# A change to a kernel

A Trainium2 kernel in raw Bass. Each change is traced through the code before it is run; then its result is given, and at the end why.

## The inputs

From the reference program:

~~~python
kernel_name = 'mk_perceiver_d2_seqx_r8_306e96'
~~~

The reference program's inputs, by name, type and shape:

~~~text
x: float32 [64, 32, 256]
ctx_2048: float32 [64, 257, 256]
itok_BxS_0_1023: int32 [64, 32]
mask_Bx1xSxS_fk0: float32 [64, 1, 32, 32]
L0_xattn_Wq: float32 [256, 256]
L0_xattn_Wk: float32 [256, 256]
L0_xattn_Wv: float32 [256, 256]
L0_xattn_Wo: float32 [256, 256]
L0_xattn_gate: float32 [1, 32, 1, 1]
L0_attn_Wq: float32 [256, 256]
L0_attn_bq: float32 [256]
L0_attn_Wk: float32 [256, 256]
L0_attn_bk: float32 [256]
L0_attn_Wv: float32 [256, 256]
L0_attn_bv: float32 [256]
L0_attn_Wo: float32 [256, 256]
L0_attn_bo: float32 [256]
L0_ffn_w1: float32 [1024, 256]
L0_ffn_g1: float32 [256]
L0_ffn_w2: float32 [1024, 256]
L0_ffn_g2: float32 [256]
L0_ffn_w3: float32 [256, 1024]
L0_ffn_g3: float32 [1024]
L1_xattn_W_kvc: float32 [256, 64]
L1_xattn_W_dq: float32 [256, 96]
L1_xattn_W_uq: float32 [96, 2048]
L1_xattn_W_qr: float32 [96, 1024]
L1_xattn_W_uk: float32 [64, 2048]
L1_xattn_W_kr: float32 [64, 64]
L1_xattn_W_uv: float32 [64, 2048]
L1_xattn_W_o: float32 [2048, 256]
L1_attn_Wq: float32 [256, 256]
L1_attn_bq: float32 [256]
L1_attn_Wk: float32 [256, 256]
L1_attn_bk: float32 [256]
L1_attn_Wv: float32 [256, 256]
L1_attn_bv: float32 [256]
L1_attn_Wo: float32 [256, 256]
L1_attn_bo: float32 [256]
L1_attn_truth_gate: float32 [1]
L1_attn_balance_gate: float32 [1]
L1_attn_order_gate: float32 [1]
L1_attn_justice_gate: float32 [1]
L1_attn_harmony_gate: float32 [1]
L1_ffn_router_w: float32 [8, 256]
L1_ffn_gate_w: float32 [8, 512, 256]
L1_ffn_up_w: float32 [8, 512, 256]
L1_ffn_down_w: float32 [8, 256, 512]
~~~

## The kernel

This version passes the check below. Parts that the changes do not touch are left out, as marked.

~~~python
from collections import namedtuple
from contextlib import ExitStack
import numpy as np
import concourse.bass as bass
from concourse import mybir
F32 = mybir.dt.float32
BF16 = mybir.dt.bfloat16
I32 = mybir.dt.int32
F16 = mybir.dt.float16
ALU = mybir.AluOpType
ACT = mybir.ActivationFunctionType
AX = mybir.AxisListType
P = 128
HID = 256
KT = HID // P
B = 64
S = 32
NT = B * S // P
BT = P // S
# ... lines 20 to 23 left out
MAGIC = 12582912.0
FMIN = float(np.finfo(np.float32).min)
# ... lines 26 to 29 left out
NE, IE = 8, 512
KVC, QC, R = 64, 96, 64
NH1 = 16
# ... lines 33 to 38 stand in the diff
MARK = 1536.0
MAGIC_MARK = MAGIC + 0x4200
class Signal:
    def __init__(self, sem, per, base=0):
        self.sem, self.per, self.base = sem, per, base
    def at(self, turn, count):
        return turn * self.per + (count + self.base)
class Chain:
    def __init__(self, sem, per):
        self.sem, self.per = sem, per
        self.turn, self.n = 0, 0
    def at(self, turn):
        self.turn, self.n = turn, 0
    def link(self, eng, ins):
        self.n += 1
        ins.then_inc(self.sem, 1)
        eng.wait_ge(self.sem, self.turn * self.per + self.n)
    def end(self):
        assert self.n == self.per, (str(self.sem), self.n, self.per)
def spread(ap, axis, n):
    v = ap.unsqueeze(axis)
    shape = list(v.shape)
    shape[axis] = n
    return v.to_broadcast(shape)
def build(nc, d, out):
# ... lines 64 to 67 left out
    def shared(name, per, turns):
        sem, base = risen[name] if name in risen else (root.enter_context(nc.semaphore(name)), 0)
        risen[name] = (sem, base + per * turns)
        return Signal(sem, per, base)
    def chain(name, per):
        return Chain(root.enter_context(nc.semaphore(name)), per)
    def keep(name, shape, dt=F32):
        return root.enter_context(nc.sbuf_tensor(name, shape, dt))
    ps = root.enter_context(nc.psum_tensor("ps", [P, 8, 512], F32))
# ... lines 77 to 102 left out
    def norm_vector(dve, n):
# ... lines 104 to 109 left out
        dve.reciprocal(rstd_all[:, :], std_all[:, :]).then_inc(rstd_ready.sem, 1)
# ... lines 111 to 114 left out
    def normed(dve, dst, t):
        return dve.tensor_scalar(dst, x_all[:, t, :], mv_all[:, t, 0:1], rstd_all[:, bass.ds(t, 1)],
                                 ALU.subtract, ALU.mult)
    x_link = chain("x_link", 1)
# ... lines 119 to 122 left out
    class Shelf:
        def __init__(self, start):
            self.top = start
        def put(self, name, shape, dt=F32):
# ... lines 127 to 133 stand in the diff
    phases = []
    def phase(make):
        with ExitStack() as mem:
            def sb(name, shape, dt=F32):
                return mem.enter_context(nc.sbuf_tensor(name, shape, dt))
# ... lines 139 to 148 left out
    def adapter_attention(sb):
# ... lines 150 to 162 left out
        xn = sb("a_xn", [P, 2, HID])
        xnT = sb("a_xnT", [P, 2, KT, P])
# ... lines 165 to 193 left out
        xn_ready, xT_psum, xT_ready = shared("xn_ready", 1, NT), shared("xT_psum", 1, NT), shared("xT_ready", 1, NT)
        qk_psum, rope_done = shared("qk_psum", 1, NT), signal("a_rope_done")
# ... lines 196 to 203 left out
        score_psum, max_ready, self_out = shared("score_psum", 4, B), shared("max_ready", 4, B), signal("a_self_out", 4)
# ... lines 205 to 218 left out
        def rows(g):
            return slice(S * (g % HA), S * (g % HA) + S)
        def sp(eng):
# ... lines 222 to 230 left out
            for b in range(B):
# ... lines 232 to 234 left out
                for r in range(HA):
                    own_rows = v_self[at:at + S, b // BT, :].rearrange("p (m r e) -> p m r e", m=KT, r=HA)
                    eng.dma_start(vbd[j][rows(r), :, rows(r)], own_rows[:, :, r, :]).then_inc(vb_loaded[j].sem, 16)
# ... lines 238 to 243 left out
        def pool(eng):
# ... lines 245 to 248 left out
            def copies(b, j, first=False):
# ... lines 250 to 253 left out
                eng.tensor_tensor(qbd[j][:, :, :, :], spread(q_all[:, :, cols], 2, HA),
                                  spread(spread(hmask[:, :], 1, KT), 3, S), ALU.mult).then_inc(self_copied.sem, 1)
            def shares(b, j):
# ... lines 257 to 259 left out
                eng.tensor_tensor(ra[j][:, :, :, :], spread(spread(rr[j][:, 0, :], 2, HA), 3, D0),
                                  spread(spread(own[:, :], 1, G0), 3, D0), ALU.mult).then_inc(ra_ready.sem, 1)
                eng.wait_ge(ra_ready.sem, ra_ready.at(b, 1))
                eng.tensor_tensor(pra[j][:, :, :, :], ra[j][:, :, :, :],
                                  spread(spread(pr[j][:, :, 2 * P], 2, HA), 3, D0), ALU.mult).then_inc(pra_ready.sem, 1)
# ... lines 265 to 276 left out
        def scalar(act):
# ... lines 278 to 280 left out
            def input_out(t, j):
                act.wait_ge(xT_psum.sem, xT_psum.at(t, 1))
                act.activation(xnT[:, j, :, :], ps[:, 0, 0:HID].rearrange("p (k c) -> p k c", k=KT),
                               ACT.Copy).then_inc(xT_ready.sem, 1)
            def self_values(t, j):
                act.wait_ge(vs_psum.sem, vs_psum.at(t, 1))
                act.activation(v_self[:, t, :], ps[:, VS_BANK[j], 0:HID], ACT.Copy).then_inc(vs_ready.sem, 1)
# ... lines 288 to 369 left out
        def vector(dve):
# ... lines 371 to 382 left out
            def rotate(t, j):
# ... lines 384 to 388 left out
                half = D0 // 2
# ... lines 390 to 491 left out
        def tensor(pe):
# ... lines 493 to 500 left out
            def turn_x(t, j):
                pe.wait_ge(xn_ready.sem, xn_ready.at(t, 1))
                pe.wait_ge(xT_ready.sem, xT_ready.at(t, 0))
                for k in range(KT):
                    ins = pe.transpose(ps[:, 0, k * P:k * P + P], xn[:, j, k * P:k * P + P], ident[:, :])
                ins.then_inc(xT_psum.sem, 1)
# ... lines 507 to 686 left out
    def self_attention(sb):
        n = 1
        NH, DH = 4, 64
        wqk, wv, wo, bqk, bvT, bo, same = b_wqk, b_wv, b_wo, b_bqk, b_bvT, b_bo, b_same
        yb = sb("b_yb", [P, HID])
        xn = sb("b_xn", [P, HID])
        xnT = sb("b_xnT", [P, KT, P])
# ... lines 694 to 703 left out
        xn_ready, xT_psum, xT_ready = shared("xn_ready", 1, NT), shared("xT_psum", 1, NT), shared("xT_ready", 1, NT)
        qk_psum, qk_ready, v_psum, v_ready = (shared("qk_psum", 1, NT), shared("qk_ready", 4, NT), shared("both_self_sub_v_psum", 1, NT),
                                              shared("both_self_exp_v_ready", 1, NT))
        s_psum, sub_done, exp_done, p_ready = (shared("s_psum", 1, NT), shared("both_ratio_ready_sub_done_r2_done", 1, NT), shared("both_scaled_exp_done_z_half", 1, NT),
                                               shared("both_ra_ready_p_ready_z_ready", 1, NT))
        pT_psum, pT_ready, o_psum, o_ready, y_psum = (shared("pT_psum", 1, NT), shared("pT_ready", 1, NT), shared("o_psum", 1, NT),
                                                      shared("both_st_psum_o_ready_kn_out", 1, NT), shared("y_psum", 1, NT))
        link = chain("b_link", 4)
        def sp(eng):
            for j in range(3):
# ... lines 714 to 720 stand in the diff
            eng.wait_ge(yb_ready.sem, yb_ready.at(0, 1))
            for t in range(NT):
                eng.wait_ge(xn_ready.sem, xn_ready.at(t, 1))
                eng.tensor_tensor(x_all[:, t, :], x_all[:, t, :], yb[:, :], ALU.add).then_inc(xb_done.sem, 1)
        def scalar(act):
# ... lines 726 to 732 left out
            def queries_out(t):
                act.wait_ge(qk_psum.sem, qk_psum.at(t, 1))
                act.wait_ge(s_psum.sem, s_psum.at(t, 0))
# ... lines 736 to 738 left out
            def values_out(t):
# ... lines 740 to 742 left out
                act.activation(v[t % 2][:, :], ps[:, 2, 0:HID], ACT.Copy).then_inc(v_ready.sem, 1)
            def absolute(m, half):
                if half == 0:
                    act.wait_ge(c_w_loaded[m].sem, c_w_loaded[m].at(1, 0))
                if m or half:
                    act.wait_ge(c_abs_sum.sem, c_abs_sum.at(0, 2 * m + half))
                act.activation(c_abs[:, :], c_wf[m][:, half * FF:half * FF + FF], ACT.Abs,
                               accum_out=c_asum[:, 2 * m + half:2 * m + half + 1]).then_inc(c_abs_sum.sem, 1)
            def exps(t):
                act.wait_ge(sub_done.sem, sub_done.at(t, 1))
                act.activation(sc[:, :, :], sc[:, :, :], ACT.Exp).then_inc(exp_done.sem, 1)
            def step(t):
                act.wait_ge(pT_psum.sem, pT_psum.at(t, 1))
# ... lines 756 to 779 left out
        def vector(dve):
            dve.wait_ge(w_loaded.sem, w_loaded.at(1, 0))
            norm_vector(dve, n)
            def front(t):
                dve.wait_ge(xT_psum.sem, xT_psum.at(t, 0))
                normed(dve, xn[:, :], t).then_inc(xn_ready.sem, 1)
            def softmax(t, first=False):
                if not first:
                    dve.wait_ge(pT_psum.sem, pT_psum.at(t, 0))
                dve.wait_ge(s_psum.sem, s_psum.at(t, 1))
# ... lines 790 to 818 left out
            def ternary(m, half):
                cols = slice(half * FF, half * FF + FF)
                dve.wait_ge(c_scale_ready.sem, c_scale_ready.at(m, 3))
                if m or half:
                    dve.wait_ge(c_wt_ready.sem, c_wt_ready.at(0, 2 * m + half))
                dve.tensor_scalar(c_neg[:, :], c_wf[m][:, cols], c_ws[:, 6, m:m + 1], None, ALU.is_lt)\
                    .then_inc(c_neg_done.sem, 1)
                dve.wait_ge(c_neg_done.sem, c_neg_done.at(0, 2 * m + half + 1))
                dve.scalar_tensor_tensor(c_wt[:, m, cols], c_wf[m][:, cols], c_ws[:, 1, m:m + 1], c_neg[:, :], ALU.is_gt,
                                         ALU.subtract).then_inc(c_wt_ready.sem, 1)
# ... lines 829 to 843 left out
        def tensor(pe):
            pe.wait_ge(w_loaded.sem, w_loaded.at(1, 0))
            def turn(t):
                pe.wait_ge(xn_ready.sem, xn_ready.at(t, 1))
# ... lines 848 to 850 left out
            def queries(t):
# ... lines 852 to 858 left out
                ins.then_inc(qk_psum.sem, 1)
# ... lines 860 to 865 left out
            def scores(t):
# ... lines 867 to 872 left out
                ins.then_inc(s_psum.sem, 1)
            def turn_weights(t):
# ... lines 875 to 877 left out
                ins.then_inc(pT_psum.sem, 1)
# ... lines 879 to 957 left out
    def ternary_ffn(sb):
# ... lines 959 to 965 left out
        am = [sb(f"c_am{j}", [P, 2]) for j in range(2)]
# ... lines 967 to 985 left out
        link, tlink = chain("c_link", 3), chain("c_tlink", 4)
# ... lines 987 to 1079 left out
        def vector(dve):
# ... lines 1081 to 1100 left out
            def largest(t, j):
                link.at(t)
                dve.wait_ge(xg_ready.sem, xg_ready.at(t, 1))
                link.link(dve, dve.tensor_reduce(am[j][:, :], xg[:, :, :], AX.X, ALU.max, apply_absolute_value=True))
# ... lines 1105 to 1144 left out
            def rounded(t):
# ... lines 1146 to 1182 left out
        def tensor(pe):
# ... lines 1184 to 1220 left out
            def fold(i):
# ... lines 1222 to 1237 left out
                elif i >= 7:
                    for a in (2 * (i - 7), 2 * (i - 7) + 1):
                        for r in range(2):
                            half = slice(64 * r, 64 * r + 64)
# ... lines 1242 to 1276 left out
    def latent_attention(sb):
# ... lines 1278 to 1281 left out
        xn = sb("d_xn", [P, 2, HID])
        xnT = sb("d_xnT", [P, 2, KT, P])
# ... lines 1284 to 1303 left out
        xn_ready, xT_psum, xT_ready = shared("xn_ready", 1, NT), shared("xT_psum", 1, NT), shared("xT_ready", 1, NT)
# ... lines 1305 to 1310 left out
        score_psum, masked, max_ready, exp_done = (shared("score_psum", 2, B), signal("d_masked", 4),
                                                   shared("max_ready", 2, B), shared("exp_done", 2, B))
# ... lines 1313 to 1363 left out
        def steps(eng, step, written_out=False):
# ... lines 1365 to 1582 left out
        def tensor(pe):
            pe.wait_ge(w_loaded.sem, w_loaded.at(1, 0))
            pe.wait_ge(d_fold_out.sem, d_fold_out.at(1, 0))
            def turn_x(t, j):
                pe.wait_ge(xn_ready.sem, xn_ready.at(t, 1))
                pe.wait_ge(xT_ready.sem, xT_ready.at(t, 0))
                for k in range(KT):
                    ins = pe.transpose(ps[:, 0, k * P:k * P + P], xn[:, j, k * P:k * P + P], ident[:, :])
                ins.then_inc(xT_psum.sem, 1)
# ... lines 1592 to 1715 left out
    def gated_attention(sb):
        n = 4
        D = 16
        NH = NH1
# ... lines 1720 to 1737 left out
        xn = sb("e_xn", [P, HID])
        xnT = sb("e_xnT", [P, KT, P])
# ... lines 1740 to 1758 left out
        half = sb("e_half", [P, NH])
# ... lines 1760 to 1764 left out
        glink, link = chain("e_glink", 3), chain("e_link", 12)
        xn_ready, xT_psum, xT_ready = shared("xn_ready", 1, NT), shared("xT_psum", 1, NT), shared("xT_ready", 1, NT)
        qk_psum, qk_ready = shared("qk_psum", 1, NT), shared("qk_ready", 3 * KT, NT)
# ... lines 1768 to 1770 left out
        s_psum, kn_psum, sc_ready = shared("s_psum", 2, NT), shared("k_psum", 1, NT), shared("both_nhT_ready_sc_ready", 1, NT)
# ... lines 1772 to 1777 left out
        pT_psum, pT_ready, o_psum = shared("pT_psum", 1, NT), shared("pT_ready", 1, NT), shared("o_psum", 1, NT)
# ... lines 1779 to 1823 left out
        def scalar(act):
# ... lines 1825 to 1829 left out
            def turned(t):
                act.wait_ge(xT_psum.sem, xT_psum.at(t, 1))
                act.activation(xnT[:, :, :], ps[:, X_BANK, 0:HID].rearrange("p (k c) -> p k c", k=KT), ACT.Copy)\
                    .then_inc(xT_ready.sem, 1)
# ... lines 1834 to 1896 left out
        def vector(dve):
# ... lines 1898 to 1928 left out
            def step(t, prev=True, more=True, more2=True):
# ... lines 1930 to 1968 left out
                dve.tensor_tensor(f[:, :, :], tt[:, :, :], spread(rc[:, LOW, :], 2, S), ALU.add).then_inc(exp_in.sem, 1)
# ... lines 1970 to 1979 left out
        def tensor(pe):
# ... lines 1981 to 1985 left out
            def turn_x(t):
                pe.wait_ge(xn_ready.sem, xn_ready.at(t, 1))
                for k in range(KT):
                    ins = pe.transpose(ps[:, X_BANK, k * P:k * P + P], xn[:, k * P:k * P + P], ident[:, :])
                ins.then_inc(xT_psum.sem, 1)
            def project(t):
# ... lines 1992 to 1998 left out
                ins.then_inc(qk_psum.sem, 1)
# ... lines 2000 to 2008 left out
            def score(t, half):
# ... lines 2010 to 2016 left out
                ins.then_inc(s_psum.sem, 1)
                if half == 0:
                    pe.wait_ge(s_psum.sem, s_psum.at(t, 1))
# ... lines 2020 to 2028 left out
            def turn_p(t):
# ... lines 2030 to 2033 left out
                ins.then_inc(pT_psum.sem, 1)
# ... lines 2035 to 2097 left out
    def experts(sb):
        n = 5
        IK = IE // P
        TOP_K = 2
        EPS = 1e-5
        SETS = TILES // 2
        wt = f_wt
        wr = sb("f_wr", [P, KT, NE])
        lower = sb("f_lower", [P, NE, NE])
# ... lines 2107 to 2113 stand in the diff
        xn_low = xn[:, :, :].bitcast(F16)
        xnT = [sb(f"f_xnT{j}", [P, 2, KT, P]) for j in range(2)]
        am = sb("f_am", [P, NT])
        xs = sb("f_xs", [P, NT])
        xi = sb("f_xi", [P, NT])
        xs3 = sb("f_xs3", [P, NT])
        rows = sb("f_rows", [P, 2, NT, ROW], I32)
        rows_h = rows[:, :, :, :].bitcast(F16)
        rows_f = rows[:, :, :, :].bitcast(F32)
        top = sb("f_top", [P, NT])
        lg = sb("f_lg", [P, NT, NE])
        ex = sb("f_ex", [P, NT, NE])
        tot = sb("f_tot", [P, NT])
        prob = sb("f_prob", [P, NT, NE])
        gt = sb("f_gt", [P, NT, NE, NE])
        eq = sb("f_eq", [P, NT, NE, NE])
        rank = sb("f_rank", [P, NT, NE])
        chosen16 = sb("f_chosen16", [P, NT, NE], BF16)
        pick = sb("f_pick", [P, 2, NT, NE])
        picked = sb("f_picked", [P, 2, NT, NE])
        got = sb("f_got", [P, 4, 2, NT])
        counts16 = sb("f_counts16", [P, P], BF16)
        ct = sb("f_ct", [P, NE])
        before = sb("f_before", [P, NE, NE])
        first = sb("f_first", [P, NE])
        slot = sb("f_slot", [P, NT, NE])
        index = sb("f_index", [P, 2, NT], I32)
# ... lines 2141 to 2146 stand in the diff
        rg = [sb(f"f_rg{j}", [P, IE]) for j in range(2)]
        rg2 = [sb(f"f_rg2{j}", [P, IE]) for j in range(2)]
        act_ = [sb(f"f_act{j}", [P, 2, IE]) for j in range(2)]
        ams = [sb(f"f_ams{j}", [P, 5, 2]) for j in range(4)]
        nh = [sb(f"f_nh{j}", [P, 2, IE]) for j in range(2)]
        nhT = [sb(f"f_nhT{j}", [P, 2, IK, P], BF16) for j in range(2)]
        ys = [sb(f"f_ys{j}", [P, 2, HID]) for j in range(2)]
# ... lines 2154 to 2171 stand in the diff
        max_done, size_done, nh_done = signal("f_max_done"), signal("f_size_done"), signal("f_nh_done")
        hT_psum, hT_ready, y_psum = signal("f_hT_psum"), signal("f_hT_ready"), shared("y_psum", 1, SETS)
        y_even, y_odd = signal("f_y_even"), signal("f_y_odd")
# ... lines 2175 to 2185 stand in the diff
                if u >= 4:
# ... lines 2187 to 2194 stand in the diff
                eng.dma_start(yab[:, t, :, :], y_store[:, :].rearrange("(s t p) c -> p t s c", s=2, p=P)[:, t, :, :])\
                    .then_inc(y_back[t // 4].sem, 16)
# ... lines 2197 to 2199 left out
        def pool(eng):
            eng.memset(magic_mark[:, :], MAGIC_MARK).then_inc(consts_ready.sem, 1)
# ... lines 2202 to 2219 stand in the diff
                for k in range(2):
                    eng.indirect_dma_start(y_store[:, :],
                                           bass.IndirectOffsetOnAxis(tile_in[u % HELD][:, k, ROW - 1:ROW], 0),
                                           ys[u % 2][:, k, :], None, bounds_check=2 * B * S - 1, oob_is_err=False)\
                        .then_inc(y_sent[u % 2].sem, 16)
        def scalar(act):
            norm_scalar(act, n)
            act.wait_ge(consts_ready.sem, consts_ready.at(1, 0))
            def turned(q):
                act.wait_ge(xT_psum.sem, xT_psum.at(q, 1))
                if q >= 2:
                    act.wait_ge(lg_psum.sem, lg_psum.at(q - 2, 1))
                act.activation(xnT[q % 2][:, :, :, :].rearrange("p t k c -> p (t k c)"), ps[:, q % 2, :], ACT.Copy)\
                    .then_inc(xT_ready.sem, 1)
            def rounds(t):
# ... lines 2235 to 2258 stand in the diff
                    act.wait_ge(up_psum.sem, up_psum.at(u - 1, 0))
                act.activation(nxT[u % 2][:, :, :, :].rearrange("p t k c -> p (t k c)"), psh[:, 0, 0:4 * P],
# ... lines 2261 to 2293 left out
        def vector(dve):
            norm_vector(dve, n)
            w3 = f_ws[:, 0, :].rearrange("p (e k) -> p e k", k=3)
            ec_link.link(dve, dve.tensor_tensor(ec[:, 0, :], w3[:, :, 0], w3[:, :, 0], ALU.mult))
            ec_link.link(dve, dve.tensor_tensor(ec[:, 0, :], ec[:, 0, :], w3[:, :, 1], ALU.mult))
            ec_link.link(dve, dve.tensor_scalar(ec[:, 1, :], w3[:, :, 2], 1.0 / 127.0, None, ALU.mult))
            ec_link.end()
            def largest(q):
# ... lines 2302 to 2370 stand in the diff
                    dve.wait_ge(sq_done.sem, sq_done.at(u, k + 1))
                    if k == 0 and u >= 2:
# ... lines 2373 to 2375 left out
            def scales(u):
                a = ams[u % 4]
                factors = tile_in[u % HELD][:, :, :].bitcast(F32)
# ... lines 2379 to 2420 left out
        def tensor(pe):
            pe.wait_ge(tables_in.sem, tables_in.at(1, 0))
            def turn_x(q):
                pe.wait_ge(xn_ready.sem, xn_ready.at(2 * q + 2, 0))
                if q >= 2:
                    pe.wait_ge(xT_ready.sem, xT_ready.at(q - 1, 0))
                for k in range(2):
                    for c in range(KT):
                        at = (k * KT + c) * P
                        ins = pe.transpose(ps[:, q % 2, at:at + P], xn[:, 2 * q + k, c * P:c * P + P], ident[:, :])
                ins.then_inc(xT_psum.sem, 1)
            def route(q):
                pe.wait_ge(xT_ready.sem, xT_ready.at(q, 1))
                for k in range(2):
                    at = (2 * q + k) * NE
                    for c in range(KT):
# ... lines 2437 to 2459 stand in the diff
                for k in range(2):
                    for c in range(KT):
# ... lines 2462 to 2485 left out
            def down(u, both):
# ... lines 2487 to 2490 left out
                for k in range(2):
                    for c in range(IK):
                        ins = pe.matmul(ps[:, (7, 1)[k], 0:HID], lhsT=nhT[u % 2][:, k, c, :],
                                        rhs=wt[:, bass.ds(both[k] + 2, 1), c * HID:c * HID + HID], start=(c == 0),
# ... lines 2495 to 2501 stand in the diff
                        for k in range(2)]
            experts_of = {0: owners(0)}
            for u in range(SETS + 2):
                if u < SETS:
                    up(u, 0, experts_of[u][0])
                    up(u, 1, experts_of[u][1])
                if u + 1 < SETS:
# ... lines 2509 to 2536 left out
    def _(act):
        act.wait_ge(const_loaded.sem, const_loaded.at(1, 0))
        act.activation(ident16[:, :], ident[:, :], ACT.Copy).then_inc(ident16_ready.sem, 1)
        act.activation(identh[:, :], ident[:, :], ACT.Copy).then_inc(ident16_ready.sem, 1)
# ... lines 2541 to 2556 left out
def tables():
# ... lines 2558 to 2568 left out
    half = R // 2
    inv = 1.0 / 10000.0 ** (np.arange(half, dtype=np.float32) / half)
    for name, length in (("d_krope", LC), ("d_qrope", S)):
        ang = (np.arange(length, dtype=np.float32)[:, None] * inv).T
        c, s = np.cos(ang), np.sin(ang)
        flat = np.ones((KVC, length), np.float32)
        t[name] = np.stack([np.concatenate([flat, c, c]), np.concatenate([0 * flat, s, -s])], 1)
    t["e_head"] = (p // S)[:, None] == np.arange(BT)[None, :]
    t["e_odd"] = (p % S // 16)[:, None] == np.arange(2)[None, :]
    t["e_bonus"] = np.broadcast_to(np.arange(S) / S * 0.05, (P, S))
    t["f_lower"] = np.broadcast_to(np.tril(np.ones((NE, NE)), -1), (P, NE, NE))
# ... lines 2580 to 2586 stand in the diff
    n = {k: np.asarray(v) for k, v in i.items()}
    def rows(w, p=P):
        return w.reshape(-1, p, w.shape[-1]).transpose(1, 0, 2)
# ... lines 2590 to 2592 left out
    o["a_wqk"] = np.stack([rows(wq), rows(wk)], 1)
    o["a_wv"] = rows(n["L0_xattn_Wv"])
    o["a_wo"] = rows(n["L0_xattn_Wo"])
# ... lines 2596 to 2615 left out
    at = np.arange(HID).reshape(KT, BT, 2, 16)
    packed = (16 * (4 * (at // 32 % BT) + 2 * (at // P) + at // 16 % 2) + at % 16).reshape(-1)
# ... lines 2618 to 2647 left out
~~~

## The check

Each version is built for the chip and then run in the instruction-level simulator with its race detector on. The run must end, and the outputs must be finite and agree with the reference within bounds. A version can fail by a data race, a semaphore race, a deadlock, NaN or inf, wrong values, a read of memory that it has not written, or a refusal by the build. The simulator fills memory that was never written with NaN and refuses most reads of bytes that still belong to an earlier tile. The race detector takes semaphore waits and drains, with what follows from them, as order. Queue order serves between TensorE's matmuls and transposes, except in the row-tile case below; on another engine it does not order a compute instruction's write after an earlier compute instruction's read, whatever the distance. It also counts as data races, when nothing orders them, two engines on one PSUM bank and 32-partition quadrant, reads included; two matmuls from different row tiles of one tiling mode into one bank and quadrant; and two Pool instructions in which different Q7 cores both read or both write the same 16 partitions, the cores being counted from each operand's start partition. A wait on an engine's compute instruction covers its earlier compute instructions. Most reads of SBUF or PSUM bytes last written under another tensor's name are refused, padding included.

## Change 1, to the kernel above

~~~diff
--- before.py
+++ after.py
@@ -33,6 +33,8 @@
 G1 = NH1 // HA
 LAYERS = 6
 TILES = 40
+REGION = 16
+STORED = 8 * REGION + 8
 ROW = HID // 2 + 4
 NOWHERE = 1 << 14
 PACK = 512.0
@@ -127,7 +129,7 @@
             at, width = self.top, 2 if dt == BF16 else 4
             self.top = at + (int(np.prod(shape[1:])) * width + 31) // 32 * 32
             return nc.alloc_sbuf_tensor_at(name, shape, dt, offset=at)
-    row_store = nc.dram_tensor("f_row_store", [TILES * P, ROW], I32)
+    row_store = nc.dram_tensor("f_row_store", [STORED * P, ROW], I32)
     y_store = nc.dram_tensor("f_y_store", [2 * B * S, HID], F32)
     f_goes = keep("f_goes", [P, 2, NT], I32)
     blank_stored = signal("f_blank_stored", 16)
@@ -714,7 +716,7 @@
                 eng.dma_start(c_wf[j][:, :], d["c_w"][:, j, :]).then_inc(c_w_loaded[j].sem, 16)
             eng.dma_start(c_g12[:, :, :], d["c_g12"].partition_broadcast(P)).then_inc(c_g12_loaded.sem, 16)
             eng.dma_start(c_g3[:, :], d["c_g3"].partition_broadcast(P)).then_inc(c_g3_loaded.sem, 16)
-            eng.dma_start(row_store[:, :].rearrange("(k p) c -> p k c", p=P), spread(d["f_blank"], 1, TILES))\
+            eng.dma_start(row_store[:, :].rearrange("(k p) c -> p k c", p=P), spread(d["f_blank"], 1, STORED))\
                 .then_inc(blank_stored.sem, 16)
         ABS_AT, MEAN_AT, TERNARY_AT = 4, 6, 8
         def pool(eng):
@@ -2107,7 +2109,7 @@
         place = sb("f_place", [P, P + P + NE])
         place16 = sb("f_place16", [P, P + P + NE], BF16)
         ones16 = sb("f_ones16", [P, P], BF16)
-        numbers = sb("f_numbers", [P, TILES])
+        numbers = sb("f_numbers", [P, TILES + NE])
         magic_mark = sb("f_magic_mark", [P, 1])
         ec = sb("f_ec", [P, 2, NE])
         xn = sb("f_xn", [P, NT, HID])
@@ -2141,6 +2143,9 @@
         ended = sb("f_ended", [P, TILES, NE - 1])
         owner = sb("f_owner", [P, TILES])
         owner_i = sb("f_owner_i", [P, TILES], I32)
+        spare = sb("f_spare", [P, NE])
+        at_tile = sb("f_at_tile", [P, TILES])
+        at_tile_i = sb("f_at_tile_i", [P, TILES], I32)
         HELD = 6
         tile_in = [sb(f"f_tile_in{j}", [P, 2, ROW], I32) for j in range(HELD)]
         nxT = [sb(f"f_nxT{j}", [P, 2, KT, P], BF16) for j in range(2)]
@@ -2154,18 +2159,18 @@
         yab = sb("f_yab", [P, NT, 2, HID])
         tables_in = shared("w_loaded", 16 * 5, 1)
         consts_ready, place_ready = shared("both_scaled_exp_done_z_half", 2, 1), shared("qk_ready", 1, 1)
-        ec_link, size_link = chain("f_ec_link", 3), chain("f_size_link", 6)
-        route_link, size_link2 = chain("f_route_link", 26), chain("f_size_link2", 3)
+        ec_link, size_link = chain("f_ec_link", 3), chain("f_size_link", 12)
+        route_link, size_link2 = chain("f_route_link", 92), chain("f_size_link2", 3)
         xn_ready, xT_psum, xT_ready = shared("xn_ready", 1, NT), shared("xT_psum", 1, 8), shared("xT_ready", 1, 8)
-        lg_psum, am_ready, size_ready = shared("qk_psum", 1, 8), shared("max_ready", 1, 8), shared("both_ms_done_dif_done", 1, 2)
+        lg_psum, am_ready, size_ready = shared("qk_psum", 1, 8), shared("max_ready", 1, 8), shared("both_ms_done_dif_done", 1, 4)
         rounded, copied, marked = shared("ot_ready", 1, NT), shared("pT_ready", 1, NT), shared("oT_ready", 1, 1)
-        lg_in, lg_exp, chosen_ready = (shared("both_nh_ready_ln_in", 1, 1), shared("both_nhT_psum_ln_done", 1, 1),
-                                       shared("both_ra_ready_p_ready_z_ready", 1, 1))
-        count_psum, count_ready, place_psum = shared("s_psum", 1, 1), shared("both_nhT_ready_sc_ready", 1, 1), shared("pT_psum", 1, 1)
-        index_ready, owner_ready, scales_ready = (shared("both_hs_in_u_done_nxf_ready", 1, 1), shared("both_h_ready_exp_done", 1, 1),
-                                                  shared("both_hs_done_kn_ready_kf_ready", 1, 2))
+        lg_in, lg_exp, chosen_ready = (shared("both_nh_ready_ln_in", 1, 4), shared("both_nhT_psum_ln_done", 1, 4),
+                                       shared("both_ra_ready_p_ready_z_ready", 1, 4))
+        count_psum, count_ready, place_psum = shared("s_psum", 1, 4), shared("both_nhT_ready_sc_ready", 1, 4), shared("pT_psum", 1, 4)
+        index_ready, owner_ready, scales_ready = (shared("both_hs_in_u_done_nxf_ready", 1, 4), shared("both_h_ready_exp_done", 3, 1),
+                                                  shared("both_hs_done_kn_ready_kf_ready", 1, 4))
         rows_out = signal("f_rows_out", 16)
-        tile_loaded = [shared(name, 16, SETS // 4) for name in ("ctx_loaded0", "ctx_loaded1", "vb_loaded0", "vb_loaded1")]
+        tile_loaded = [shared(name, 32, SETS // 4) for name in ("ctx_loaded0", "ctx_loaded1", "vb_loaded0", "vb_loaded1")]
         nxT_psum, nxT_ready = shared("nxT_psum", 1, SETS), shared("nxT_ready", 1, SETS)
         up_psum = shared("both_up_psum_t_done", 2, SETS)
         rg_done, sq_done, a_done = signal("f_rg_done", 2), signal("f_sq_done", 2), signal("f_a_done", 2)
@@ -2175,11 +2180,13 @@
         y_sent = [signal(f"f_y_sent{j}", 32) for j in range(2)]
         y_back = [shared(f"c_w_loaded{j}", 16, 4) for j in range(3)] + [shared("c_g3_loaded", 16, 4)]
         one_added, x_final = shared("v_out", 1, NT), signal("f_x_final")
-        QB = 4
+        GROUPS, GT = 4, 4
         def sp(eng):
             for dst, name in ((wr, "f_wr"), (lower, "f_lower"), (place, "f_place"), (numbers, "f_numbers"),
                               (f_goes, "f_goes")):
                 eng.dma_start(dst[:], d[name]).then_inc(tables_in.sem, 16)
+            stored = row_store[:, :].rearrange("(n p) c -> p n c", p=P)
+            eng.wait_ge(owner_ready.sem, owner_ready.at(0, 3))
             eng.wait_ge(rows_out.sem, rows_out.at(2 * NT, 0))
             for u in range(SETS):
                 j = u % HELD
@@ -2187,8 +2194,10 @@
                     eng.wait_ge(tile_loaded[u % 4].sem, tile_loaded[u % 4].at(u // 4, 0))
                 if u >= HELD:
                     eng.wait_ge(y_sent[u % 2].sem, y_sent[u % 2].at((u - HELD) // 2 + 1, 0))
-                eng.dma_start(tile_in[j][:, :, :], row_store[2 * u * P:2 * (u + 1) * P, :].rearrange("(k p) c -> p k c", k=2))\
-                    .then_inc(tile_loaded[u % 4].sem, 16)
+                for k in range(2):
+                    place_of = eng.value_load(at_tile_i[0:1, 2 * u + k:2 * u + k + 1], min_val=0, max_val=STORED - 1)
+                    eng.dma_start(tile_in[j][:, k:k + 1, :], stored[:, bass.ds(place_of, 1), :])\
+                        .then_inc(tile_loaded[u % 4].sem, 16)
             for j in range(2):
                 eng.wait_ge(y_sent[j].sem, y_sent[j].at(SETS // 2, 0))
             for t in range(NT):
@@ -2202,18 +2211,16 @@
             eng.memset(ones16[:, :], 1.0).then_inc(consts_ready.sem, 1)
             eng.wait_ge(tables_in.sem, tables_in.at(1, 0))
             eng.tensor_copy(rows[:, :, :, ROW - 2:ROW], spread(f_goes[:, :, :], 3, 2)).then_inc(marked.sem, 1)
-            for t in range(NT):
-                eng.wait_ge(rounded.sem, rounded.at(t, 1))
-                eng.tensor_copy(rows_h[:, :, t, 0:HID], spread(xn_low[:, t, 0:2 * HID:2], 1, 2)).then_inc(copied.sem, 1)
             eng.wait_ge(marked.sem, marked.at(0, 1))
-            eng.wait_ge(copied.sem, copied.at(NT, 0))
             eng.wait_ge(blank_stored.sem, blank_stored.at(1, 0))
-            eng.wait_ge(scales_ready.sem, scales_ready.at(0, 2))
-            eng.wait_ge(index_ready.sem, index_ready.at(0, 1))
-            for s in range(2):
-                for t in range(NT):
-                    eng.indirect_dma_start(row_store[:, :], bass.IndirectOffsetOnAxis(index[:, s, t:t + 1], 0),
-                                           rows[:, s, t, :], None).then_inc(rows_out.sem, 16)
+            for g in range(GROUPS):
+                eng.wait_ge(copied.sem, copied.at(GT * g + GT, 0))
+                eng.wait_ge(scales_ready.sem, scales_ready.at(g, 1))
+                eng.wait_ge(index_ready.sem, index_ready.at(g, 1))
+                for s in range(2):
+                    for t in range(GT * g, GT * g + GT):
+                        eng.indirect_dma_start(row_store[:, :], bass.IndirectOffsetOnAxis(index[:, s, t:t + 1], 0),
+                                               rows[:, s, t, :], None).then_inc(rows_out.sem, 16)
             for u in range(SETS):
                 eng.wait_ge(y_even.sem, y_even.at(u, 1))
                 eng.wait_ge(y_odd.sem, y_odd.at(u, 1))
@@ -2235,24 +2242,33 @@
                 act.wait_ge(xT_psum.sem, xT_psum.at(t // 2, 1))
                 act.activation(xn[:, t, :], xn[:, t, :], ACT.Identity, bias=magic_mark[:, 0:1],
                                scale=xi[:, t:t + 1]).then_inc(rounded.sem, 1)
-            for q in range(4):
-                turned(q)
+            def packed(t):
+                act.wait_ge(rounded.sem, rounded.at(t, 1))
+                act.activation(rows_h[:, :, t, 0:HID], spread(xn_low[:, t, 0:2 * HID:2], 1, 2), ACT.Copy)\
+                    .then_inc(copied.sem, 1)
+            def exponents(g):
+                act.wait_ge(lg_in.sem, lg_in.at(g, 1))
+                act.activation(ex[:, GT * g:GT * g + GT, :], lg[:, GT * g:GT * g + GT, :], ACT.Exp).then_inc(lg_exp.sem, 1)
+            def counts_out(g):
+                act.wait_ge(count_psum.sem, count_psum.at(g, 1))
+                rows_of = GT * NE * (g + 1)
+                act.activation(counts16[0:rows_of, :], ps[0:rows_of, 3, 0:P], ACT.Copy).then_inc(count_ready.sem, 1)
+            turned(0)
+            turned(1)
             act.wait_ge(tables_in.sem, tables_in.at(1, 0))
             act.activation(place16[:, :], place[:, :], ACT.Copy).then_inc(place_ready.sem, 1)
-            act.wait_ge(size_ready.sem, size_ready.at(0, 1))
-            for q in range(4, 8):
-                rounds(2 * (q - 4))
-                turned(q)
-                rounds(2 * (q - 4) + 1)
-            act.wait_ge(size_ready.sem, size_ready.at(0, 2))
-            for t in range(8, 12):
-                rounds(t)
-            act.wait_ge(lg_in.sem, lg_in.at(0, 1))
-            act.activation(ex[:, :, :], lg[:, :, :], ACT.Exp).then_inc(lg_exp.sem, 1)
-            for t in range(12, NT):
-                rounds(t)
-            act.wait_ge(count_psum.sem, count_psum.at(0, 1))
-            act.activation(counts16[:, :], ps[:, 3, 0:P], ACT.Copy).then_inc(count_ready.sem, 1)
+            for g in range(GROUPS):
+                act.wait_ge(size_ready.sem, size_ready.at(g, 1))
+                for t in range(GT * g, GT * g + GT):
+                    rounds(t)
+                if g < 3:
+                    turned(2 * g + 2)
+                    turned(2 * g + 3)
+                exponents(g)
+                for t in range(GT * g, GT * g + GT - 1):
+                    packed(t)
+                counts_out(g)
+                packed(GT * g + GT - 1)
             def inputs_out(u):
                 act.wait_ge(nxT_psum.sem, nxT_psum.at(u, 1))
                 if u >= 2:
@@ -2302,69 +2318,87 @@
                 dve.wait_ge(xn_ready.sem, xn_ready.at(2 * q + 2, 0))
                 dve.tensor_reduce(am[:, 2 * q:2 * q + 2], xn[:, 2 * q:2 * q + 2, :], AX.X, ALU.max,
                                   apply_absolute_value=True).then_inc(am_ready.sem, 1)
-            def sizes(h):
-                half = slice(8 * h, 8 * h + 8)
-                dve.wait_ge(am_ready.sem, am_ready.at(QB * h + QB, 0))
-                size_link.link(dve, dve.tensor_scalar(xs[:, half], am[:, half], EPS, 1.0 / 127.0, ALU.max, ALU.mult))
-                dve.reciprocal(xi[:, half], xs[:, half]).then_inc(size_ready.sem, 1)
-                size_link.link(dve, dve.tensor_tensor(xs3[:, half], xs[:, half], xs[:, half], ALU.mult))
-                size_link.link(dve, dve.tensor_tensor(xs3[:, half], xs3[:, half], xs[:, half], ALU.mult))
-            for q in range(8):
-                for k in range(2):
-                    normed(dve, xn[:, 2 * q + k, :], 2 * q + k).then_inc(xn_ready.sem, 1)
-                if q >= 1:
-                    largest(q - 1)
-                if q == QB:
-                    sizes(0)
-            largest(7)
-            sizes(1)
+            def sizes(g):
+                four = slice(GT * g, GT * g + GT)
+                dve.wait_ge(am_ready.sem, am_ready.at(2 * g + 2, 0))
+                size_link.link(dve, dve.tensor_scalar(xs[:, four], am[:, four], EPS, 1.0 / 127.0, ALU.max, ALU.mult))
+                dve.reciprocal(xi[:, four], xs[:, four]).then_inc(size_ready.sem, 1)
+                size_link.link(dve, dve.tensor_tensor(xs3[:, four], xs[:, four], xs[:, four], ALU.mult))
+                size_link.link(dve, dve.tensor_tensor(xs3[:, four], xs3[:, four], xs[:, four], ALU.mult))
+            def inputs(g):
+                for t in range(GT * g, GT * g + GT):
+                    normed(dve, xn[:, t, :], t).then_inc(xn_ready.sem, 1)
+                for q in (2 * g, 2 * g + 1):
+                    largest(q)
+                sizes(g)
             rl = route_link
-            dve.wait_ge(lg_psum.sem, lg_psum.at(8, 0))
-            logits = ps[:, 2, 0:NT * NE].rearrange("p (t e) -> p t e", e=NE)
-            rl.link(dve, dve.tensor_reduce(top[:, :], logits, AX.X, ALU.max))
-            dve.tensor_tensor(lg[:, :, :], logits, spread(top[:, :], 2, NE), ALU.subtract).then_inc(lg_in.sem, 1)
-            dve.wait_ge(lg_exp.sem, lg_exp.at(0, 1))
-            rl.link(dve, dve.tensor_reduce(tot[:, :], ex[:, :, :], AX.X, ALU.add))
-            rl.link(dve, dve.reciprocal(tot[:, :], tot[:, :]))
-            rl.link(dve, dve.tensor_tensor(prob[:, :, :], ex[:, :, :], spread(tot[:, :], 2, NE), ALU.mult))
-            pj, pi = spread(prob[:, :, :], 2, NE), spread(prob[:, :, :], 3, NE)
-            dve.wait_ge(tables_in.sem, tables_in.at(1, 0))
-            dve.tensor_tensor(gt[:, :, :, :], pj, pi, ALU.is_gt)
-            rl.link(dve, dve.tensor_tensor(eq[:, :, :, :], pj, pi, ALU.is_equal))
-            rl.link(dve, dve.tensor_tensor(eq[:, :, :, :], eq[:, :, :, :], spread(lower[:, :, :], 1, NT), ALU.mult))
-            rl.link(dve, dve.tensor_tensor(gt[:, :, :, :], gt[:, :, :, :], eq[:, :, :, :], ALU.add))
-            rl.link(dve, dve.tensor_reduce(rank[:, :, :], gt[:, :, :, :], AX.X, ALU.add))
-            dve.tensor_scalar(chosen16[:, :, :], rank[:, :, :], TOP_K - 0.5, None, ALU.is_lt).then_inc(chosen_ready.sem, 1)
-            dve.tensor_scalar(pick[:, 0, :, :], rank[:, :, :], 0.0, None, ALU.is_equal)
-            rl.link(dve, dve.tensor_scalar(pick[:, 1, :, :], rank[:, :, :], 1.0, None, ALU.is_equal))
-            def take(q, what):
-                rl.link(dve, dve.tensor_tensor(picked[:, :, :, :], pick[:, :, :, :], what, ALU.mult))
-                rl.link(dve, dve.tensor_reduce(got[:, q, :, :], picked[:, :, :, :], AX.X, ALU.add))
-            take(1, spread(prob[:, :, :], 1, 2))
-            take(2, spread(spread(ec[:, 0, :], 1, NT), 1, 2))
-            dve.tensor_tensor(rows_f[:, :, :, ROW - 4], got[:, 2, :, :], spread(xs3[:, :], 1, 2), ALU.mult)\
-                .then_inc(scales_ready.sem, 1)
-            dve.wait_ge(place_psum.sem, place_psum.at(0, 1))
+            def route(g):
+                four = slice(GT * g, GT * g + GT)
+                dve.wait_ge(lg_psum.sem, lg_psum.at(2 * g + 2, 0))
+                logits = ps[:, 2, GT * NE * g:GT * NE * (g + 1)].rearrange("p (t e) -> p t e", e=NE)
+                rl.link(dve, dve.tensor_reduce(top[:, four], logits, AX.X, ALU.max))
+                dve.tensor_tensor(lg[:, four, :], logits, spread(top[:, four], 2, NE), ALU.subtract).then_inc(lg_in.sem, 1)
+                dve.wait_ge(lg_exp.sem, lg_exp.at(g, 1))
+                rl.link(dve, dve.tensor_reduce(tot[:, four], ex[:, four, :], AX.X, ALU.add))
+                rl.link(dve, dve.reciprocal(tot[:, four], tot[:, four]))
+                rl.link(dve, dve.tensor_tensor(prob[:, four, :], ex[:, four, :], spread(tot[:, four], 2, NE), ALU.mult))
+                pj, pi = spread(prob[:, four, :], 2, NE), spread(prob[:, four, :], 3, NE)
+                if g == 0:
+                    dve.wait_ge(tables_in.sem, tables_in.at(1, 0))
+                dve.tensor_tensor(gt[:, four, :, :], pj, pi, ALU.is_gt)
+                rl.link(dve, dve.tensor_tensor(eq[:, four, :, :], pj, pi, ALU.is_equal))
+                rl.link(dve, dve.tensor_tensor(eq[:, four, :, :], eq[:, four, :, :], spread(lower[:, :, :], 1, GT), ALU.mult))
+                rl.link(dve, dve.tensor_tensor(gt[:, four, :, :], gt[:, four, :, :], eq[:, four, :, :], ALU.add))
+                rl.link(dve, dve.tensor_reduce(rank[:, four, :], gt[:, four, :, :], AX.X, ALU.add))
+                dve.tensor_scalar(chosen16[:, four, :], rank[:, four, :], TOP_K - 0.5, None, ALU.is_lt)\
+                    .then_inc(chosen_ready.sem, 1)
+                dve.tensor_scalar(pick[:, 0, four, :], rank[:, four, :], 0.0, None, ALU.is_equal)
+                rl.link(dve, dve.tensor_scalar(pick[:, 1, four, :], rank[:, four, :], 1.0, None, ALU.is_equal))
+            def take(g, q, what):
+                four = slice(GT * g, GT * g + GT)
+                rl.link(dve, dve.tensor_tensor(picked[:, :, four, :], pick[:, :, four, :], what, ALU.mult))
+                rl.link(dve, dve.tensor_reduce(got[:, q, :, four], picked[:, :, four, :], AX.X, ALU.add))
+            def factors_of(g):
+                four = slice(GT * g, GT * g + GT)
+                take(g, 1, spread(prob[:, four, :], 1, 2))
+                take(g, 2, spread(spread(ec[:, 0, :], 1, GT), 1, 2))
+                take(g, 3, spread(spread(ec[:, 1, :], 1, GT), 1, 2))
+                rl.link(dve, dve.tensor_tensor(tot[:, four], got[:, 1, 0, four], got[:, 1, 1, four], ALU.add))
+                rl.link(dve, dve.reciprocal(tot[:, four], tot[:, four]))
+                rl.link(dve, dve.tensor_tensor(got[:, 1, :, four], got[:, 1, :, four], spread(tot[:, four], 1, 2), ALU.mult))
+                dve.tensor_tensor(rows_f[:, :, four, ROW - 4], got[:, 2, :, four], spread(xs3[:, four], 1, 2), ALU.mult)
+                dve.tensor_tensor(rows_f[:, :, four, ROW - 3], got[:, 1, :, four], got[:, 3, :, four], ALU.mult)\
+                    .then_inc(scales_ready.sem, 1)
+            def places(g):
+                four = slice(GT * g, GT * g + GT)
+                dve.wait_ge(place_psum.sem, place_psum.at(g, 1))
+                rl.link(dve, dve.tensor_tensor(slot[:, four, :],
+                                               ps[:, 4, GT * NE * g:GT * NE * (g + 1)].rearrange("p (t e) -> p t e", e=NE),
+                                               spread(numbers[:, TILES:TILES + NE], 1, GT), ALU.add))
+                take(g, 0, spread(slot[:, four, :], 1, 2))
+                dve.tensor_copy(index[:, :, four], got[:, 0, :, four]).then_inc(index_ready.sem, 1)
+            inputs(0)
+            inputs(1)
+            for g in range(GROUPS):
+                route(g)
+                factors_of(g)
+                places(g)
+                if g + 2 < GROUPS:
+                    inputs(g + 2)
             count = ps[:, 4, P:P + NE]
             rl.link(dve, dve.tensor_scalar(ct[:, :], count, 1.0 / P, (P - 1.0) / P - 0.5 + 0.5 / P, ALU.mult, ALU.add))
             rl.link(dve, dve.tensor_scalar(ct[:, :], ct[:, :], MAGIC, None, ALU.add))
+            dve.tensor_scalar(spare[:, :], ct[:, :], MAGIC + REGION, -1.0, ALU.subtract, ALU.mult)
             rl.link(dve, dve.scalar_tensor_tensor(before[:, :, :], spread(ct[:, :], 1, NE), MAGIC, lower[:, :, :],
                                                   ALU.subtract, ALU.mult))
             rl.link(dve, dve.tensor_reduce(first[:, :], before[:, :, :], AX.X, ALU.add))
-            rl.link(dve, dve.scalar_tensor_tensor(slot[:, :, :], spread(first[:, :], 1, NT), float(P),
-                                                  ps[:, 4, 0:P].rearrange("p (t e) -> p t e", e=NE), ALU.mult, ALU.add))
-            take(0, spread(slot[:, :, :], 1, 2))
-            dve.tensor_copy(index[:, :, :], got[:, 0, :, :]).then_inc(index_ready.sem, 1)
-            dve.tensor_tensor(ended[:, :, :], spread(numbers[:, :], 2, NE - 1), spread(first[:, 1:NE], 1, TILES),
-                              ALU.is_ge).then_inc(owner_ready.sem, 1)
-            take(3, spread(spread(ec[:, 1, :], 1, NT), 1, 2))
-            rl.link(dve, dve.tensor_tensor(tot[:, :], got[:, 1, 0, :], got[:, 1, 1, :], ALU.add))
-            rl.link(dve, dve.reciprocal(tot[:, :], tot[:, :]))
-            rl.link(dve, dve.tensor_tensor(got[:, 1, :, :], got[:, 1, :, :], spread(tot[:, :], 1, 2), ALU.mult))
-            dve.tensor_tensor(rows_f[:, :, :, ROW - 3], got[:, 1, :, :], got[:, 3, :, :], ALU.mult)\
-                .then_inc(scales_ready.sem, 1)
+            rl.link(dve, dve.tensor_tensor(ended[:, :, :], spread(numbers[:, 0:TILES], 2, NE - 1),
+                                           spread(first[:, 1:NE], 1, TILES), ALU.is_ge))
             rl.link(dve, dve.tensor_reduce(owner[:, :], ended[:, :, :], AX.X, ALU.add))
             dve.tensor_scalar(owner_i[:, :], owner[:, :], 3.0, None, ALU.mult).then_inc(owner_ready.sem, 1)
+            rl.link(dve, dve.tensor_tensor(ended[:, :, :], ended[:, :, :], spread(spare[:, 0:NE - 1], 1, TILES), ALU.mult))
+            rl.link(dve, dve.tensor_reduce(at_tile[:, :], ended[:, :, :], AX.X, ALU.add))
+            dve.tensor_tensor(at_tile_i[:, :], at_tile[:, :], numbers[:, 0:TILES], ALU.add).then_inc(owner_ready.sem, 2)
             rl.end()
             def products(u):
                 for k in range(2):
@@ -2437,23 +2471,40 @@
                         ins = pe.matmul(ps[:, 2, at:at + NE], lhsT=xnT[q % 2][:, k, c, :], rhs=wr[:, c, :],
                                         start=(c == 0), stop=(c == KT - 1))
                 ins.then_inc(lg_psum.sem, 1)
+            chosen = chosen16[:, :, :].rearrange("p t e -> p (t e)")
+            def place_rows(g):
+                mine, upto = slice(GT * NE * g, GT * NE * (g + 1)), GT * NE * (g + 1)
+                pe.wait_ge(chosen_ready.sem, chosen_ready.at(g, 1))
+                if g == 0:
+                    pe.wait_ge(place_ready.sem, place_ready.at(0, 1))
+                    pe.wait_ge(consts_ready.sem, consts_ready.at(1, 0))
+                pe.matmul(ps[0:upto, 3, 0:P], lhsT=chosen[:, 0:upto], rhs=ones16[:, :], start=True, stop=True)\
+                    .then_inc(count_psum.sem, 1)
+                pe.matmul(ps[:, 4, mine], lhsT=place16[:, 0:P], rhs=chosen[:, mine], start=True, stop=False)
+                pe.wait_ge(count_ready.sem, count_ready.at(g, 1))
+                ins = pe.matmul(ps[:, 4, mine], lhsT=counts16[0:upto, :],
+                                rhs=place16[0:upto, P + GT * NE * g:P + GT * NE * (g + 1)], start=False, stop=True)
+                if g == GROUPS - 1:
+                    ins = pe.matmul(ps[:, 4, P:P + NE], lhsT=counts16[:, :], rhs=place16[:, 2 * P:2 * P + NE],
+                                    start=True, stop=True)
+                ins.then_inc(place_psum.sem, 1)
             turn_x(0)
-            for q in range(8):
-                if q < 7:
-                    turn_x(q + 1)
-                route(q)
-            chosen = chosen16[:, :, :].rearrange("p t e -> p (t e)")
-            pe.wait_ge(chosen_ready.sem, chosen_ready.at(0, 1))
-            pe.wait_ge(place_ready.sem, place_ready.at(0, 1))
-            pe.wait_ge(consts_ready.sem, consts_ready.at(1, 0))
-            pe.matmul(ps[:, 3, 0:P], lhsT=chosen, rhs=ones16[:, :], start=True, stop=True).then_inc(count_psum.sem, 1)
-            pe.matmul(ps[:, 4, 0:P], lhsT=place16[:, 0:P], rhs=chosen, start=True, stop=False)
-            pe.wait_ge(count_ready.sem, count_ready.at(0, 1))
-            pe.matmul(ps[:, 4, 0:P], lhsT=counts16[:, :], rhs=place16[:, P:2 * P], start=False, stop=True)
-            pe.matmul(ps[:, 4, P:P + NE], lhsT=counts16[:, :], rhs=place16[:, 2 * P:2 * P + NE], start=True, stop=True)\
-                .then_inc(place_psum.sem, 1)
+            turn_x(1)
+            route(0)
+            turn_x(2)
+            route(1)
+            turn_x(3)
+            route(2)
+            route(3)
+            for g in range(GROUPS):
+                place_rows(g)
+                if g + 2 < GROUPS:
+                    turn_x(2 * g + 4)
+                    turn_x(2 * g + 5)
+                    route(2 * g + 4)
+                    route(2 * g + 5)
             def turn_in(u):
-                pe.wait_ge(tile_loaded[u % 4].sem, tile_loaded[u % 4].at(u // 4, 16))
+                pe.wait_ge(tile_loaded[u % 4].sem, tile_loaded[u % 4].at(u // 4, 32))
                 if u >= 1:
                     pe.wait_ge(nxT_ready.sem, nxT_ready.at(u - 1, 1))
                 values = tile_in[u % HELD][:, :, :].bitcast(F16)
@@ -2495,7 +2546,7 @@
                                         stop=(c == IK - 1))
                 ins.then_inc(y_psum.sem, 1)
             pe.wait_ge(ident16_ready.sem, ident16_ready.at(0, 2))
-            pe.wait_ge(owner_ready.sem, owner_ready.at(0, 2))
+            pe.wait_ge(owner_ready.sem, owner_ready.at(0, 3))
             turn_in(0)
             def owners(u):
                 return [pe.value_load(owner_i[0:1, 2 * u + k:2 * u + k + 1], min_val=0, max_val=3 * (NE - 1))
@@ -2580,7 +2631,7 @@
     q = np.arange(P)
     same, earlier = (q % NE)[:, None] == (q % NE)[None, :], (q // NE)[:, None] < (q // NE)[None, :]
     t["f_place"] = np.concatenate([p[:, None] < p[None, :], same & earlier, (q % NE)[:, None] == np.arange(NE)[None, :]], 1)
-    t["f_numbers"] = np.broadcast_to(np.arange(TILES), (P, TILES))
+    t["f_numbers"] = np.broadcast_to(np.concatenate([np.arange(TILES), np.arange(NE) * REGION * P]), (P, TILES + NE))
     t["d_keyno"] = np.broadcast_to(np.arange(LC), (P, LC))
     return {k: f32(v) for k, v in t.items()}
 def layouts(i):
~~~

### Trace

1. The hunks, in order.
   - Constants: `REGION = 16`, `STORED = 8*16+8 = 136`.
   - `row_store` grows to 136 tiles, and the blanking DMA grows with it.
   - `numbers` is `[P, 48]`. `spare`, `at_tile` and `at_tile_i` are new.
   - Semaphore counts change: `size_link` 12, `route_link` 92, several shared signals 4 per run, `owner_ready` 3, `tile_loaded` 32.
   - SP loads each tile through a register offset.
   - Pool drops its row copies and scatters in four groups.
   - ACT gains `packed`, `exponents` and `counts_out`, run per group.
   - DVE is split into `inputs`, `route`, `factors_of` and `places`, with g = 0..3.
   - PE gets `place_rows(g)`, interleaved with `turn_x` and `route`, on banks 0, 1, 2, 3 and 4.
   - The `f_numbers` table gains eight region starts.

2. Chain counts. `sizes` makes 3 links, times 4 gives 12.
   - `route` links top, tot, reciprocal, prob, eq, eq, gt, rank and pick: 9.
   - `factors_of` makes 3 takes of 2 links, plus 3: 9.
   - `places` makes 1 + 2 = 3.
   - So 21 × 4 = 84. The tail adds ct, ct, before, first, ended, owner, ended and at_tile: 8. The total is 92, so `rl.end()` holds.

3. `owner_ready`: `owner_i` adds 1 and `at_tile_i` adds 2. SP and PE both wait for 3, which needs both increments. `tile_loaded`: each of four semaphores gets two DMAs of 16 per set; `turn_in` waits for the full 32, and SP waits `at(u // 4, 0)` before it reuses the semaphore. A partial count cannot satisfy either wait.

4. Can the stored address leave the tensor? `spare = (ct - (MAGIC+16)) * -1` gives 16 - tiles. Tile t owned by expert e goes to t plus the sum of spares of the experts before e. Worst case is t = 39, owner 7: 39 + 112 - first[7]. Each expert has at most 2048/128 = 16 tiles and the total is at least 32, so first[7] ≥ 16 and the address is at most 135. `max_val=STORED - 1` is 135. In range.

5. Is any new operand unwritten or illegal? `spare`, `at_tile` and `owner` are written by DVE before their reads. `spare` is two instructions long of order before its read, and the later `rl.link` waits on the same engine cover it. `numbers[:, TILES:]` comes with the table. `place16` is copied whole. `counts_out(0)` writes 32 partitions and PE reads `counts16[0:32]`; at g = 3 all 128 are written before the 128-partition read. `packed` reads and writes SBUF on ACT. All are legal for their engines.

6. Deadlock, by hand. PE: `turn_x(0)`, `turn_x(1)`, `route(0)`, `turn_x(2)` needs `xn_ready` 6, which `inputs(1)` gives without waiting on PE. ACT does `turned(0)`, `turned(1)`, `rounds(0..3)`, `turned(2)` with `lg_psum` ≥ 1, `turned(3)` with `lg_psum` ≥ 2. PE reaches `route(1)` before it needs `xT_ready` 3. Then `exponents(0)` needs DVE `route(0)`, which needs `lg_psum` 2. `place_rows(0)` needs `chosen_ready` 1, then `count_ready` 1 from ACT. `places(0)` and `inputs(2)` follow, freeing `turn_x(4)`. In the last trip `g + 2 < GROUPS` is false on both engines. Nothing waits in a circle.

7. Bank 3 and bank 4. PE's count matmul of group g+1 comes after PE waited `count_ready.at(g, 1)`, so ACT's read of bank 3 is over. PE writes bank 4 for g+1 only after `chosen_ready.at(g+1, 1)`, which DVE raises after `places(g)` read bank 4; a wait covers that engine's earlier instructions. The later `start=True` clears bits over the bank but not data, and earlier groups are already complete in disjoint columns. Ordered.

8. Bank 2. DVE `route(0)` waits `lg_psum.at(2 * 0 + 2, 0)`, that is 2, then reads `ps[:, 2, 0:32]` twice: in the `tensor_reduce` to `top` and in the subtraction to `lg`. Before the change the wait was `lg_psum.at(8, 0)`, after the last router matmul. What does PE do after its second increment? It runs `turn_x(3)`, then `route(2)`, writing `ps[:, 2, 32:40]` and on, then `route(3)`. These are the same bank and all four quadrants.

9. Does any wait close that? `route(2)` waits only `xT_ready.at(2, 1)` = 3, raised by ACT `turned(2)`. `turned(2)` waits `xT_psum` 3 and `lg_psum` 1, and follows `rounds(0..3)` on `size_ready` 1, which DVE raised in `inputs(0)`, before the logits read. `route(3)` waits `xT_ready` 4 from `turned(3)`, whose `lg_psum.at(1, 1)` = 2 is PE's own. `exponents(0)`, the first ACT wait on `lg_in`, stands after `turned(3)`. So no increment after DVE's read reaches PE before `route(2)` and `route(3)`. Nor does DVE wait for 4. The pair is unordered both ways.

10. Later trips. DVE `route(1)` waits for 4 and reads columns 32..63, while PE, after `place_rows(0)`, issues `route(4)` and `route(5)` on `xT_ready` 5 and 6; ACT reaches `turned(4)` and `turned(5)` before `exponents(1)`. The same gap holds for g = 2 against `route(6)` and `route(7)`. Only g = 3, with a wait for 8, is clear. Disjoint columns do not help: the Trainium skill's PSUM page says a collision goes by bank and 32-partition quadrant, not address, and that the hardware does not arbitrate.

11. Pool's scatter: each group waits `copied`, `scales_ready` and `index_ready`, which cover ACT's `packed` and DVE's `rows_f` and `index`. SP waits for all `rows_out` before loading. Closed.

12. Weighing: counts, addresses and waits elsewhere hold. The one fault is bank 2, where DVE's logits read for groups 0 to 2 is unordered with PE's router matmuls for the next group. The code shows it without hidden lines, and the detector counts such a pair whatever the timing. The forecast is a data race on PSUM bank 2, first in group 0.

Verdict before the run: it fails with a data race (chance of passing: 4 in 100).

### Result

The version failed with a data race.

~~~text
PsumBankConflict: PSUM bank conflict (core 0): DVE READ(ps) and the earlier PE WRITE(ps) both use PSUM bank 2, partitions 0-31, and nothing orders them: the earlier instruction is PE instruction #7959 and engine DVE is only synchronized with PE instructions through #7951.
Prior Instruction I-14448 :  PE Matmult out=[dt.float32@ps_set+1064:[[4096, 128], [1, 8]]] in=[dt.float32@f_wr_set+8:[[16, 128], [1, 8]], dt.float32@f_xnT0_set+384:[[512, 128], [1, 128]]] start_tensor_calc=False stop_tensor_calc=True tile_size=(128, 128) tile_position=(0, 0)  update:S[qk_psum]++1
Current Instruction I-9690 : DVE TensorReduce wait:S[qk_psum]>=50 out=[dt.float32@f_top_set:[[16, 128], [1, 4]]] in=[dt.float32@ps_set+1024:[[4096, 128], [8, 4], [1, 8]]] op=AluOpType.max axis=AxisListType.X  update:S[f_route_link]++1
~~~

## Trying a fix

Steps 8 and 9 found it. The write at `ps_set+1064`, column 40, is PE #7959, last matmul of `route(2)`; DVE's `qk_psum>=50` covers only #7951, ending `route(1)`. PE must wait for `lg_in`, raised at DVE's last logits read, also for step 10's groups.

~~~diff
--- before.py
+++ after.py
@@ -2466,4 +2466,6 @@
             def route(q):
                 pe.wait_ge(xT_ready.sem, xT_ready.at(q, 1))
+                if q >= 2:
+                    pe.wait_ge(lg_in.sem, lg_in.at(q // 2, 0))
                 for k in range(2):
                     at = (2 * q + k) * NE
~~~

Before `route(2)`, `route(4)` and `route(6)` PE now waits for 1, 2 and 3 `lg_in` increments, so both logits reads are over. DVE raises each before it waits for `lg_exp`, and `turn_x(3)`, `turn_x(5)` and `turn_x(7)` precede these waits, so ACT is not held and no circle forms. No count changes. A second fault may remain in the reused semaphores, in the short-row matmuls on bank 4 or in SP's register loads. Chance of passing: 77 in 100.

The patched version passed the check.

The run confirms that the added wait removes the bank 2 race and hides no second fault that the check finds; the patched version was not run on a chip. It cures the fault by order. For `route(3)`, `route(5)` and `route(7)` the wait adds nothing, since the even call before each has it. Given up is PE's overlap of the next group's router matmuls with DVE's logits reads; the transposes still run ahead.

## Why change 1 failed

The deciding rule, from the check's statement and the Trainium skill's PSUM page, goes by bank and 32-partition quadrant, so disjoint columns do not help. Before the change DVE's wait for `lg_psum.at(8, 0)` put every router matmul ahead of the read. On a chip an actual overlap raises `PSUM_COLLISION` and mostly returns wrong data to the reader; whether the two would overlap there was not tested.

The trace in hindsight. Steps 8 and 9 decided it and hold, and the message bears out step 12's forecast of group 0. Step 10's later pairs, groups 1 and 2, were not reached by the failing run; by the code they are real, and the patched version orders them with the same wait. Step 5's count of two instructions for `spare` is wrong: five DVE instructions stand between its write and its read, and the waits of the links among them order the pair all the same. Its pass, with the rest of the change left alone, agrees with the link count of 92, the address bound of 135 and the absence of a deadlock.

To carry over. When one batched PSUM read is split into groups so that TensorE can work ahead, check whether the shortened wait still covers every matmul into that bank and quadrant, including later groups in other columns; if not, add an order from the read to the next group's matmuls or give each group its own bank.
